# A change to a kernel

A Trainium2 kernel in raw Bass. Each change is traced through the code before it is run; then its result is given, and at the end why.

## The inputs

From the reference program:

~~~python
kernel_name = 'mk_decoder_postln_d2_seqx_r8_c8c1a5'
~~~

The reference program's inputs, by name, type and shape:

~~~text
x: float32 [8, 128, 128]
ctx_768: float32 [8, 120, 96]
L0_attn_W_qkv: float32 [768, 128]
L0_attn_W_proj: float32 [128, 256]
L0_attn_lambda_q1: float32 [8]
L0_attn_lambda_q2: float32 [8]
L0_attn_lambda_k1: float32 [8]
L0_attn_lambda_k2: float32 [8]
L0_xattn_Wq: float32 [128, 128]
L0_xattn_bq: float32 [128]
L0_xattn_Wk: float32 [96, 128]
L0_xattn_bk: float32 [128]
L0_xattn_Wv: float32 [96, 128]
L0_xattn_bv: float32 [128]
L0_ffn_router_w: float32 [128, 8]
L0_ffn_w1: float32 [8, 128, 512]
L0_ffn_w2: float32 [8, 512, 128]
L1_attn_Wqkv: float32 [16, 128, 24]
L1_attn_bqkv: float32 [16, 24]
L1_attn_Wout: float32 [128, 128]
L1_attn_bout: float32 [128]
L1_xattn_w_q: float32 [128, 1024]
L1_xattn_w_kv: float32 [96, 2048]
L1_xattn_w_out: float32 [1024, 128]
L1_xattn_b_out: float32 [128]
L1_ffn_router_w: float32 [128, 16]
L1_ffn_router_b: float32 [16]
L1_ffn_w1: float32 [16, 128, 256]
L1_ffn_b1: float32 [16, 256]
L1_ffn_w2: float32 [16, 256, 128]
L1_ffn_b2: float32 [16, 128]
~~~

## The kernel

This version passes the check below. Parts that the changes do not touch are left out, as marked.

~~~python
from contextlib import ExitStack
import numpy as np
import concourse.bass as bass
from concourse import mybir
F32 = mybir.dt.float32
BF16 = mybir.dt.bfloat16
F32R = mybir.dt.float32r
I32 = mybir.dt.int32
ALU = mybir.AluOpType
ACT = mybir.ActivationFunctionType
AX = mybir.AxisListType
P = 128
B = 8
T = B * P
HALF = T // 2
L = 120
CD = 96
NH = 16
HD = 8
XD = 64
PAIRS = NH // 2
E0 = 8
F0 = 512 // P
E1 = 16
TOPK = 4
F1 = 256 // P
PARTS = 3
QUAD = 32
PIECES = 2
HEAD_BITS = -4096
EPS = 1e-5
RING = 8
LOADS = 3
LEAD = (6, 4, 2, 5, 4)
AHEAD_KEYS = 6
FIRST_KEYS = 2
BIG = -1e30
BANK_M0, BANK_M1, BANK_S, BANK_T, BANK_O = 0, 1, 2, 4, 6
BANK_V, BANK_M = 6, 7
BANK_PART = (BANK_M0, BANK_M1, BANK_O, BANK_O + 1)
C_ID, C_TRI, C_COSQ, C_SINQ, C_COSK, C_SINK, C_CS, C_CT = (P * n for n in range(8))
C_IOTA = 8 * P
C_R8 = C_IOTA + T
C_R16 = C_R8 + B * E0
C_EOFF = C_R16 + B * E1
C_SLOT = C_EOFF + B * E0
C_ALL = C_SLOT + E0
C_PICK = C_ALL
C_HOST = C_PICK + 4 * P
def constant_table():
    t = np.zeros((P, C_HOST), np.float32)
    n = np.arange(P)
    t[:, C_ID:C_ID + P] = np.eye(P)
    t[:, C_TRI:C_TRI + P] = n[:, None] <= n[None, :]
    inv = (1.0 / np.float32(10000.0) ** (np.arange(0, 2 * HD, 2, dtype=np.float32) / np.float32(2 * HD)))
    angle = (n.astype(np.float32)[None, :] * inv.astype(np.float32)[:, None]).astype(np.float32)
    cos, sin = np.tile(np.cos(angle), (NH, 1)), np.tile(np.sin(angle), (NH, 1))
    scale = HD ** -0.5
    t[:, C_COSQ:C_COSQ + P], t[:, C_SINQ:C_SINQ + P] = cos * scale, sin * scale
    t[:, C_COSK:C_COSK + P], t[:, C_SINK:C_SINK + P] = cos, sin
    t[:, C_CS:C_CS + P] = np.where(n[None, :] > n[:, None], BIG, 0.0)
    t[:, C_CT:C_CT + P] = np.where(n[:, None] > n[None, :], BIG, 0.0)
    t[:, C_IOTA:C_IOTA + T] = np.arange(T)[None, :]
    t[:, C_R8:C_R8 + B * E0] = (np.arange(B * E0) % 8 != 0)[None, :]
    t[:, C_R16:C_R16 + B * E1] = (np.arange(B * E1) % E1 != 0)[None, :]
    t[:, C_EOFF:C_EOFF + B * E0] = (np.arange(B * E0) // B * P)[None, :]
    quadrant, of_head, of_batch = n // QUAD, n % 16 // 4, n % 4
    for k in range(4):
        t[:, C_PICK + k * P:C_PICK + (k + 1) * P] = ((of_head == quadrant) & (of_batch == k))[:, None]
    t[:, C_SLOT:C_SLOT + E0] = np.arange(E0)[None, :] * P + n[:, None]
    return t
class Turns:
    def __init__(self, count):
        order = [("s", v, h) for v in range(2) for h in range(2)]
        for n in range(count):
            order += [("t", n, 0), ("t", n, 1)]
            if n + 2 < count:
                order += [("s", n + 2, 0), ("s", n + 2, 1)]
        self.order, self.at = order, {use: p for p, use in enumerate(order)}
    def first_bank(self, kind, v, h):
        return 2 * (self.at[kind, v, h] % 3)
    def earlier(self, kind, v, h):
        p = self.at[kind, v, h]
        return self.order[p - 3] if p >= 3 else None
class Chain:
    def __init__(self, eng, sem):
        self.eng, self.sem, self.n = eng, sem, 0
    def __call__(self, ins):
        ins.then_inc(self.sem, 1)
        self.n = self.n + 1
    def wait(self):
        self.eng.wait_ge(self.sem, self.n)
    def enter(self, i, first, stride):
        self.entered, self.stride = self.n, stride
        self.n = (i - first) * stride + self.entered
    def leave(self, times):
        self.n = self.entered + times * self.stride
def decoder_kernel(nc, d, out):
    with ExitStack() as ctx:
        def sb(name, shape, dt=F32):
            return ctx.enter_context(nc.sbuf_tensor(name, shape, dt))
        def sem(name):
            return ctx.enter_context(nc.semaphore(name))
        ps = ctx.enter_context(nc.psum_tensor("ps", [P, 8, 512], F32))
        con = sb("con", [P, C_ALL])
        identb, trib, onesb, causS, causT = (sb(n, [P, P], BF16) for n in ("identb", "trib", "onesb", "causS", "causT"))
        one = sb("one", [P, 1])
        xres = sb("xres", [P, B, P])
        racc = sb("racc", [P, B, P])
        xT = sb("xT", [P, T])
        ctxT = sb("ctxT", [CD, B * L])
        wqk0 = sb("wqk0", [P, 4, P])
        wv0 = sb("wv0", [P, 2 * P])
        wproj0 = sb("wproj0", [P, 2, P])
        lamin = sb("lamin", [P, 4, HD])
        lams = sb("lams", [P, 8])
        wqB, wkB, wvB = sb("wqB", [P, P]), sb("wkB", [CD, P]), sb("wvB", [CD, P])
        bqB, bkB, bvB = sb("bqB", [P, 1]), sb("bkB", [P, 1]), sb("bvB", [P, P])
        rw0 = sb("rw0", [P, E0])
        with nc.sbuf_tensor("late", [P, 2, 4, HALF], F32R) as late:
            pass
        w1a = sb("w1a", [P, E0, F0 * P])
        w2a = sb("w2a", [P, E0, F0, P])
        before = w2a[:].rearrange("p e f n -> p (e f n)")
        kTB = before[:, 0:960].rearrange("p (a b) -> p a b", a=2)
        vB = before[:, 1024:1024 + B * 132].rearrange("p (b n) -> p b n", b=B)
        wqkD, wvD, woD = sb("wqkD", [P, 2, P]), sb("wvD", [P, P]), sb("woD", [P, P])
        bqkD, bvD, boD = sb("bqkD", [P, 2]), sb("bvD", [P, P]), sb("boD", [P, P])
        boE = sb("boE", [P, P])
        rw1, rb1, b2s = sb("rw1", [P, E1]), sb("rb1", [P, E1]), sb("b2s", [E1, P])
        with nc.sbuf_tensor("near", [P, 2, 4, HALF], F32R) as near:
            pass
        weightsE = sb("weightsE", [P, 2, 16, P])
        pick = sb("pick", [P, 4, P], F32R)
        probs = sb("probs", [P, 2, 16, P])
        outT = sb("outT", [P, 512])
# ... lines 137 to 151 left out
        def area(at, *shape, dt=F32, rows=P):
            n = int(np.prod(shape)) * (2 if dt == BF16 else 4) // 4
            a = arena[0:rows, at:at + n]
            if dt == BF16:
                a = a.bitcast(BF16)
            names = "abcd"[:len(shape)]
            return a.rearrange(f"p ({' '.join(names)}) -> p {' '.join(names)}",
                               **dict(zip(names[1:], shape[1:]))) if len(shape) > 1 else a
# ... lines 160 to 178 left out
        def keys_E(n, half):
            cols = slice(half * 480, (half + 1) * 480)
            if n < 4:
                return kA[:, n, cols]
            if n < AHEAD_KEYS:
                at = 2 * (n - 4) + half
                return kB[:, at] if at < 3 else wqk0[:].rearrange("p a b -> p (a b)")[:, 0:480]
            return kE[:, n - AHEAD_KEYS, cols]
# ... lines 187 to 189 left out
        def vE(n):
            if n < 4:
                return area(9216 + n * T, B, P, rows=L)
            return before[0:L, (n - 4) * T:(n - 3) * T].rearrange("p (b n) -> p b n", b=B)
# ... lines 194 to 199 left out
        ROW = 4 * HALF
        KEYS = PIECES * P * ROW
        stacks = nc.dram_tensor("stacks", [2 * KEYS], F32, kind="Internal")
        ident = con[:, C_ID:C_ID + P]
        fill = onesb[:].unsqueeze(1).to_broadcast([P, 4, P])
        def bank(n, k=1):
            return ps[:, n, :] if k == 1 else ps[:, n:n + k, :].rearrange("p a b -> p (a b)")
        def tiles(ap, n, w):
            return ap[:, 0:n * w].rearrange("p (a b) -> p a b", b=w)
        maxima_bank = bank(BANK_M)[:, 0:P]
        def pair_of(turns, kind, v, h):
            first = turns.first_bank(kind, v, h)
            return ps[:, first:first + 2, :].rearrange("p a (t n) -> p (a t) n", n=P)
        def place(v, count):
            return v // (count // 2), v % (count // 2) // 2, v % 2
        def over(ap, n):
            return ap.unsqueeze(1).to_broadcast([ap.shape[0], n, ap.shape[1]])
        def half_of(ap, half):
            return ap[:, 4 * half:4 * half + 4, :]
        def early(n, k):
            return isinstance(n, int) and n < k
        def late_head(n, count):
            return isinstance(n, int) and n >= count
        def along(ap, n):
            return ap.unsqueeze(2).to_broadcast([ap.shape[0], ap.shape[1], n])
# ... lines 225 to 230 left out
        class Heads:
            def __init__(self, n, turns):
# ... lines 233 to 243 left out
                self.mt = sem(n + "_mt")
                self.mc = sem(n + "_mc")
                self.st = sem(n + "_st")
                self.exp = sem(n + "_exp")
# ... lines 248 to 256 left out
        A, D = Heads("a", 0), Heads("d", NH // RING)
# ... lines 258 to 280 left out
            def load(dst, src, signal):
                sp.dma_start(dst, src).then_inc(signal, 16)
# ... lines 283 to 302 left out
            def load_stacks(a, v, count):
                c, m, half = place(v, count)
                at = 4 * HD * m * ROW + (2 * c + half) * HALF
                slot, signal = v % RING, a.stack[v % RING]
                sp.dma_start(keys_of[slot].bitcast(F32), bass.AP(stacks, KEYS + 4 * HD * m * ROW + at, [[ROW, 8 * HD], [0, 2], [1, HALF]])
                             ).then_inc(signal, 16)
                for p in range(PIECES):
                    sp.dma_start(queries_of[slot][p:P:2, :].bitcast(F32), bass.AP(stacks, p * P * ROW + at, [[ROW, 4 * HD], [0, 2], [1, HALF]])
                                 ).then_inc(signal, 16)
            def heads(a, first, count, total):
                for v in range(first, first + count):
                    if v >= RING:
                        sp.wait_ge(a.st, 2 * (v - RING + 1))
                    load_stacks(a, v, total)
            def keep_queries(c, p):
                sp.dma_start(bass.AP(stacks, p * P * ROW + c * T, [[ROW, P], [1, T]]), rope[:, 2 * c + 1 - p, :]).then_inc(A.kept, 16)
            def keep_keys(c, p):
                sp.dma_start(bass.AP(stacks, KEYS + p * ROW + c * T, [[2 * ROW, P], [1, T]]), rope[:, 4 + 2 * c + 1 - p, :]
                             ).then_inc(A.kept, 16)
# ... lines 322 to 358 left out
            def weights(pair, slot):
                sp.dma_start(wE[:, slot, :], d["wqE"][:, bass.ds(pair * P, P)]).then_inc(e_w[slot], 16)
# ... lines 361 to 370 left out
            def up_weights(e, slot):
                sp.dma_start(w1s[:, slot, :], d["w1b"][bass.ds(e, 1), :, :]).then_inc(g_w1[slot], 16)
                sp.dma_start(b1s[:, slot, :], d["b1"][bass.ds(e, 1), :, :]).then_inc(g_w1[slot], 16)
            def down_weights(e, slot):
                sp.dma_start(w2s[:, slot, :, :], d["w2b"][bass.ds(e, 1), :, :, :]).then_inc(g_w2[slot], 16)
# ... lines 376 to 392 left out
        def _(pool):
            for n, (tile, value) in enumerate((
                    (onesb[:], 1.0), (one[:], 1.0), (mhalf[:], -0.5), (vB[:, :, P:P + 1], 1.0), (vs[:], 0.0),
                    (vs[:, :, :, 16:17], 1.0))):
                nc.gpsimd.memset(tile, value).then_inc(fixed, 1)
                pool.wait_ge(fixed, n + 1)
            pch = Chain(pool, pchain)
            def sum_rotary(n, turn):
                pool.wait_ge(A.mul, turn)
                nc.gpsimd.tensor_tensor(rope[:, 2 * n, :], rope[:, 2 * n, :], rope[:, 2 * n + 1, :],
                                        ALU.subtract if n % 2 == 0 else ALU.add).then_inc(A.full, 1)
            def low_piece(a, n, turn):
                pool.wait_ge(a.hi, turn)
                nc.gpsimd.tensor_tensor(rope[:, 2 * n, :], rope[:, 2 * n, :], rope[:, 2 * n + 1, :], ALU.subtract
                                        ).then_inc(a.qlo, 1)
            def values(a, v, count):
                c, m, half = place(v, count)
                wide = 16 if a is A else 8
                at = 64 * m + (0 if a is A else 8 * c)
                tiles_of = vall[:, 4 * half:4 * half + 4, 64 * m:64 * m + 64].rearrange("p b (j d) -> p j b d", j=4)
                if a is D:
                    tiles_of = tiles_of[:, :, :, 8 * c:8 * c + 8]
                nc.gpsimd.tensor_copy(vs[:, v % 2, :, 0:wide].rearrange("p (j b) d -> p j b d", j=4), tiles_of).then_inc(a.vs, 1)
            def split_maxima(a, v):
                pool.wait_ge(a.mhi, v + 1)
                nc.gpsimd.tensor_tensor(mparts[:, v % 2, :, 16:32], over(negm[:, v % 2, :], 4), mparts[:, v % 2, :, 0:16],
                                        ALU.subtract).then_inc(a.msplit, 1)
            def add_outputs(v):
                c, m, half = place(v, NH)
                pool.wait_ge(A.div, v + 1)
                second = ot[:, half]
                pch(nc.gpsimd.tensor_tensor(second, second, along(lams[:, 5:6].to_broadcast([P, 16]), 16), ALU.mult))
                pch.wait()
                both = oall[:, 4 * half:4 * half + 4, 64 * m:64 * m + 64].rearrange("p b (j d) -> p j b d", j=4)
                nc.gpsimd.tensor_tensor(both, both, second.rearrange("p (j b) d -> p j b d", j=4), ALU.add).then_inc(A.norm, 1)
            def heads(a, count):
                pool.wait_ge(a.vall, 4 if a is A else 2)
                split_maxima(a, 0)
                split_maxima(a, 1)
                for n in range(count + 2):
# ... lines 433 to 436 left out
                    if n + 2 < count:
                        split_maxima(a, n + 2)
                    if a is A and n - 2 >= NH // 2:
                        add_outputs(n - 2)
            sum_rotary(0, 1)
            sum_rotary(1, 2)
            low_piece(A, 0, 2)
            sum_rotary(3, 4)
            low_piece(A, 1, 3)
            low_piece(A, 3, 4)
            def rsqrt(k, half):
                s = slice(4 * half, 4 * half + 4)
                pool.wait_ge(ln_var, 2 * k + half + 1)
                pch(nc.gpsimd.tensor_scalar(rstd[:, s], mv[:, s, 1], EPS, None, ALU.add))
                pch.wait()
                nc.gpsimd.tensor_tensor(rstd[:, s], rstd[:, s], mhalf[:, s], ALU.pow).then_inc(ln_rstd, 1)
            def add_bias(k, bias):
                pool.wait_ge(ln_xT, 2 * k)
                pool.wait_ge(ln_out, 2 * k)
                nc.gpsimd.tensor_tensor(xres[:], xres[:], over(bias[:], B), ALU.add).then_inc(resb, 1)
            heads(A, NH)
            rsqrt(0, 0)
            rsqrt(0, 1)
            pool.wait_ge(ld_x, 16 * 7)
            add_bias(1, bvB)
            rsqrt(1, 0)
            rsqrt(1, 1)
            pool.wait_ge(A.norm, NH // 2)
            nc.gpsimd.memset(vs[:, :, :, 8:9], 1.0).then_inc(fixed, 1)
            pool.wait_ge(fixed, 7)
            rsqrt(2, 0)
            rsqrt(2, 1)
            pool.wait_ge(ld_d, 16 * 11)
            add_bias(3, boD)
            low_piece(D, 0, 1)
            heads(D, PAIRS)
            rsqrt(3, 0)
            rsqrt(3, 1)
            add_bias(4, boE)
            def pair_norm(n, slot):
                for g in range(4):
                    pool.wait_ge(e_rz, n * 4 + g + 1)
                    weights = probs[:, slot, 4 * g:4 * g + 4, 0:L]
                    nc.gpsimd.tensor_tensor(weights, weights, along(rzE[:, slot, 4 * g:4 * g + 4], L), ALU.mult
                                            ).then_inc(e_norm, 1)
            with pool.Fori(0, PAIRS // 2) as i:
                for u in range(2):
                    pair_norm(i * 2 + u, u)
            rsqrt(4, 0)
            rsqrt(4, 1)
            rsqrt(5, 0)
            rsqrt(5, 1)
        @block.tensor
        def _(pe):
            mm = nc.tensor.matmul
            def keep_busy(count, at):
                for _ in range(count):
                    mm(bank(at), onesb[:], fill, start=True, stop=True)
            def free_banks(a, kind, n):
                for h in range(2):
                    old = a.use.earlier(kind, n, h)
                    if old is not None:
                        pe.wait_ge(a.max if old[0] == "s" else a.exp, 2 * old[1] + old[2] + 1)
            def head_banks(a, kind, n, causal, mask):
                free_banks(a, kind, n)
                banks = [bank(a.use.first_bank(kind, n, j // 2) + j % 2) for j in range(4)]
                if causal:
                    for o in banks:
                        mm(tiles(o, 4, P), identb[:], over(mask[:], 4), start=True, stop=False)
                return banks
            def scores(a, n, causal):
                q, k = queries_of[n % RING], keys_of[n % RING]
                banks = head_banks(a, "s", n, causal, causS)
                for b in range(4):
                    cols = slice(b * P, (b + 1) * P)
                    for j in range(4):
                        rows = slice(QUAD * j, QUAD * j + QUAD)
                        last = mm(banks[j][:, cols], q[rows, cols], k[rows, cols], start=not causal, stop=not causal or b == 3)
                        if b == 3 and j % 2 == 1:
                            last.then_inc(a.s, 1)
            def scores_t(a, n, causal):
                q, k = queries_of[n % RING], keys_of[n % RING]
                banks = head_banks(a, "t", n, causal, causT)
                pe.wait_ge(a.mc, n + 1)
                for b in range(4):
                    cols = slice(b * P, (b + 1) * P)
                    for j in range(4):
                        rows = slice(QUAD * j, QUAD * j + QUAD)
                        mm(banks[j][:, cols], k[rows, cols], q[rows, cols], start=not causal, stop=False)
                    for j in range(4):
                        rows = slice(QUAD * j, QUAD * j + QUAD)
                        last = mm(banks[j][:, cols], pick[rows, b, :], mT[rows, n % 2, :], start=False, stop=not causal or b == 3)
                        if b == 3 and j % 2 == 1:
                            last.then_inc(a.st, 1)
            def head_maxima(a, n):
                pe.wait_ge(a.msplit, n + 1)
                if n >= 1:
                    pe.wait_ge(a.mc, n)
                if n >= 3:
                    pe.wait_ge(a.div, n - 2)
                nc.tensor.transpose(maxima_bank, mparts[:, n % 2].rearrange("p a b -> p (a b)"), ident).then_inc(a.mt, 1)
            def head_values(a, n, part):
                if part == 0:
                    pe.wait_ge(a.vs, n + 1)
                    if n >= 1:
                        pe.wait_ge(a.ot, n)
                pe.wait_ge(a.exp, 2 * n + part + 1)
                for t in range(8 * part, 8 * part + 8):
                    j, k = divmod(t, 4)
                    last = mm(bank(BANK_V)[32 * k:32 * k + 32, j * P:(j + 1) * P], vs[:, n % 2, t, :], probs[:, n % 2, t, :],
                              start=True, stop=True)
                if part == 1:
                    last.then_inc(a.pv, 1)
            def head_token(a, n, count):
                pe.wait_ge(a.ot, n + 1)
                pe.wait_ge(a.mc, min(n + 3, count))
                if a is A and n + 2 > FIRST_KEYS:
                    pe.wait_ge(ka_copied, min(n + 2 - FIRST_KEYS, 2 * AHEAD_KEYS))
                if n >= 1:
                    pe.wait_ge(a.div, n)
                for k in range(4):
                    last = nc.tensor.transpose(bank(BANK_M)[:, k * P:(k + 1) * P], outT[:, k * P:(k + 1) * P], ident)
                last.then_inc(a.to, 1)
            def keys_ahead(n, pair, half):
                if pair == 0 and half == 0:
                    pe.wait_ge(ld_d, 16 * 11)
                pe.wait_ge(A.mc, n + 2)
                pe.wait_ge(A.div, n - 1)
                mm(bank(BANK_M)[:, 0:480], wkA[:, pair * P:(pair + 1) * P], ctxT[:, half * 480:(half + 1) * 480],
                   start=True, stop=True).then_inc(ka_made, 1)
            def heads(a, count, causal):
                def loaded(n):
                    pe.wait_ge(a.stack[n % RING], (a.turns + n // RING + 1) * 16 * LOADS)
                for n in range(2):
                    loaded(n)
                    scores(a, n, causal)
                    keep_busy(LEAD[n], BANK_V)
                head_maxima(a, 0)
                keep_busy(LEAD[2], BANK_V)
                for n in range(count + 2):
                    if n < count:
                        scores_t(a, n, causal)
                    if n == 0:
                        keep_busy(LEAD[3], BANK_V)
                    if n >= 2:
                        head_token(a, n - 2, count)
                    if 0 <= n - 1 < count:
                        head_values(a, n - 1, 0)
                    if n + 2 < count:
                        loaded(n + 2)
                        scores(a, n + 2, causal)
                    if n + 1 < count:
                        head_maxima(a, n + 1)
                    if n == 0:
                        keep_busy(LEAD[4], BANK_V)
                    if 0 <= n - 1 < count:
                        head_values(a, n - 1, 1)
                    if a is A and 0 <= n - FIRST_KEYS < 2 * AHEAD_KEYS:
                        keys_ahead(n, *divmod(n - FIRST_KEYS, 2))
            def finish(a, chunks, w):
                keep_busy(5, BANK_T)
                pe.wait_ge(a.norm, PAIRS)
                per = 4 // chunks
                banks = (BANK_S, BANK_S + 1, BANK_T, BANK_T + 1)
                for g in range(B // per):
                    for k in range(per):
                        for c in range(chunks):
                            o = bank(banks[g])[:, (k * chunks + c) * P:(k * chunks + c + 1) * P]
                            last = nc.tensor.transpose(o, oall[:, g * per + k, c * P:(c + 1) * P], ident)
                    last.then_inc(a.post, 1)
                for half in range(2):
                    pe.wait_ge(a.postc, (half + 1) * B // per // 2)
                    for k in range(4):
                        b = 4 * half + k
                        for c in range(chunks):
                            last = mm(bank(BANK_O + half)[:, k * P:(k + 1) * P], oT[:, b, c, :],
                                      w[:, c, :] if chunks == 2 else w[:],
                                      start=c == 0, stop=c == chunks - 1)
                    last.then_inc(a.y, 1)
            def to_feature_half(k, half, first=BANK_M0):
                pe.wait_ge(ln_out, 2 * k + half + 1)
                for j in range(4):
                    last = nc.tensor.transpose(bank(first + half)[:, j * P:(j + 1) * P], xres[:, 4 * half + j, :], ident)
                last.then_inc(ln_tp, 1)
            def to_feature(k):
                for half in range(2):
                    to_feature_half(k, half)
            pe.wait_ge(fixed, 1)
            keep_busy(9, BANK_M0)
            pe.wait_ge(ld_a, 32)
            for t in range(4):
                for half in range(2):
                    if t == 0 and half == 1:
                        pe.wait_ge(ld_h, 16)
                    last = mm(bank(2 * t + half), wqk0[:, t, :], xT[:, half * HALF:(half + 1) * HALF],
                              start=True, stop=True)
                last.then_inc(A.qk, 1)
            pe.wait_ge(ld_b, 16)
            pe.wait_ge(A.mul, 2)
            for g in range(4):
                for k in range(2):
                    b = 2 * g + k
                    last = mm(bank(g)[:, k * 256:(k + 1) * 256], xT[:, b * P:(b + 1) * P], wv0[:], start=True, stop=True)
                last.then_inc(A.vps, 1)
            pe.wait_ge(ld_x, 16 * 7)
            pe.wait_ge(A.mul, 4)
            for half in range(2):
                mm(bank(4 + half)[:, 0:480], wkB[:], ctxT[:, half * 480:(half + 1) * 480],
                   start=True, stop=True).then_inc(bkv, 1)
            for half in range(2):
                for k in range(4):
                    b = 4 * half + k
                    last = mm(bank(6 + half)[0:L, k * P:(k + 1) * P], ctxT[:, b * L:(b + 1) * L], wvB[:],
                              start=True, stop=True)
                last.then_inc(bkv, 1)
            pe.wait_ge(A.vall, 4)
            keep_busy(4, BANK_M0)
            pe.wait_ge(bkvc, 4)
            pe.wait_ge(fixed, 6)
            pe.wait_ge(tables, 5)
            heads(A, NH, causal=False)
            finish(A, 2, wproj0)
            keep_busy(10, BANK_T)
            to_feature(0)
            for half in range(2):
                pe.wait_ge(ln_xT, half + 1)
                mm(bank(BANK_S + half), wqB[:], xT[:, half * HALF:(half + 1) * HALF], start=True, stop=True).then_inc(b_q, 1)
            kb = before[:, 0:960]
            for half in range(2):
                pe.wait_ge(b_qc, half + 1)
                for k in range(4):
                    b = 4 * half + k
                    last = mm(bank(BANK_T + half)[:, k * L:(k + 1) * L], qB[:, b, :], kb[:, b * L:(b + 1) * L],
                              start=True, stop=True)
                last.then_inc(b_s, 1)
            for half in range(2):
                pe.wait_ge(b_exp, half + 1)
                for k in range(4):
                    last = nc.tensor.transpose(bank(BANK_S + half)[0:L, k * P:(k + 1) * P], probs[:, 0, 4 * half + k, 0:L],
                                               ident)
                last.then_inc(b_pt, 1)
            for g, (lo, hi) in enumerate(((0, 3), (3, 6), (6, 8))):
                o = bank((BANK_T, BANK_T + 1, BANK_O + 1)[g])
                pe.wait_ge(b_ptc, 1 if hi <= 4 else 2)
                for b in range(lo, hi):
                    last = mm(o[:, (b - lo) * 129:(b - lo + 1) * 129], probs[0:L, 1, b, :], vB[0:L, b, 0:129],
                              start=True, stop=True)
                last.then_inc(b_pv, 1)
            keep_busy(10, BANK_M1)
            to_feature(1)
            pe.wait_ge(ld_r, 16 * 2)
            for b in range(B):
                pe.wait_ge(ln_xT, 2 + b // 4 + 1)
                last = mm(bank(BANK_S)[:, b * E0:(b + 1) * E0], xT[:, b * P:(b + 1) * P], rw0[:], start=True, stop=True)
            last.then_inc(f_log, 1)
            keep_busy(4, BANK_M0)
            pe.wait_ge(f_one, 2)
            mm(bank(BANK_S + 1)[:, 0:B * E0], trib[:], smb[:, 0, :], start=True, stop=False)
            mm(bank(BANK_S + 1)[:, 0:B * E0], onesb[:], smb[:, 1, :], start=False, stop=True).then_inc(f_cnt, 1)
            pe.wait_ge(f_slot, 1)
            keep_busy(5, BANK_M0)
            pe.wait_ge(f_part, 2)
            pe.wait_ge(f_mid, 2)
            pe.wait_ge(f_hi, 2)
            for b in range(B):
                pe.wait_ge(f_sel, b + 1)
                for half in range(2):
                    for p in range(PARTS):
                        last = mm(bank(BANK_O + half), xpart[:, p, b, :], sel[:, b, half * HALF:(half + 1) * HALF],
                                  start=b == 0 and p == 0, stop=b == B - 1 and p == PARTS - 1)
                if b == B - 1:
                    last.then_inc(f_xin, 1)
            for b in range(B):
                last = mm(bank(BANK_T + b // 4)[:, b % 4 * P:(b % 4 + 1) * P],
                          sm[:, 9, b:b + 1].to_broadcast([P, P]), ident, start=True, stop=True)
                if b % 4 == 3:
                    last.then_inc(f_srow, 1)
            pe.wait_ge(ld_f, 16 * 2)
            for e in range(E0 + 1):
                if e < E0:
# ... lines 717 to 719 left out
                    for f in range(F0):
                        last = mm(bank(BANK_S + e % 2)[:, f * P:(f + 1) * P], w1a[:, e, f * P:(f + 1) * P],
                                  xin[:, e * P:(e + 1) * P], start=True, stop=True)
                    last.then_inc(f_up, 1)
                if e > 0:
# ... lines 725 to 731 left out
            for b in range(B):
                o = bank(BANK_T + b // 4)[:, b % 4 * P:(b % 4 + 1) * P]
                for e in range(E0):
                    if b == 0 and e % 2 == 0:
                        pe.wait_ge(f_epart, e // 2 + 1)
                    for p in range(PARTS):
                        last = mm(o, selT[:, e, b * P:(b + 1) * P], epart[:, p, e, :],
                                  start=e == 0 and p == 0, stop=e == E0 - 1 and p == PARTS - 1)
                if b % 4 == 3:
                    last.then_inc(f_y, 1)
            keep_busy(10, BANK_S)
            to_feature(2)
            def project_values(n, first):
                for half in range(2):
                    if 1 <= n < AHEAD_KEYS:
                        pe.wait_ge(e_vc, 2 * (n - 1) + half + 1)
                    for k in range(4):
                        b = 4 * half + k
                        last = mm(bank(first + half)[0:L, k * P:(k + 1) * P], ctxT[:, b * L:(b + 1) * L],
                                  wvA[:, n * P:(n + 1) * P], start=True, stop=True)
                    last.then_inc(e_v, 1)
            def project_late_keys(k):
                if k > 0:
                    pe.wait_ge(e_kc, 2 * k)
                for half in range(2):
                    mm(bank(BANK_T + half)[:, 0:480], wkL[:, k * P:(k + 1) * P], ctxT[:, half * 480:(half + 1) * 480],
                       start=True, stop=True).then_inc(e_k, 1)
            pe.wait_ge(f_r, 2)
            for t in range(2):
                for half in range(2):
                    pe.wait_ge(ln_xT, 4 + half + 1)
                    last = mm(bank(2 + 2 * t + half), wqkD[:, t, :], xT[:, half * HALF:(half + 1) * HALF],
                              start=True, stop=True)
                last.then_inc(D.qk, 1)
            for half in range(2):
                for k in range(4):
                    b = 4 * half + k
                    last = mm(bank(6 + half)[:, k * P:(k + 1) * P], xT[:, b * P:(b + 1) * P], wvD[:], start=True, stop=True)
                last.then_inc(D.vps, 1)
            pe.wait_ge(e_wv, 32)
# ... lines 772 to 775 left out
            pe.wait_ge(e_vc, 2 * AHEAD_KEYS)
            heads(D, PAIRS, causal=True)
            finish(D, 1, woD)
            def project_queries(n, slot):
                for half in range(2):
                    if n >= 2:
                        pe.wait_ge(e_oc, 2 * (n - 2) + half + 1)
                    mm(bank(BANK_O + half), wE[:, slot, :], xT[:, half * HALF:(half + 1) * HALF],
                       start=True, stop=True).then_inc(e_q, 1)
            def pair_scores(n, slot, half):
                first = (BANK_S, BANK_M0)[half]
# ... lines 787 to 789 left out
                for k in range(4):
                    b = 4 * half + k
                    for j in range(2):
                        rows = slice(XD * j, XD * j + XD)
                        last = mm(bank(first + j)[:, k * L:(k + 1) * L], qE[rows, slot, b, :],
                                  keys_E(n, half)[rows, k * L:(k + 1) * L], start=True, stop=True)
                        if k == 3:
                            last.then_inc(e_s, 1)
            def pair_weights(n, slot, g):
                pe.wait_ge(e_norm, n * 4 + g + 1)
                if n == 0:
                    pe.wait_ge(e_kc, 4)
                if not early(4 * n + g, 2):
                    pe.wait_ge(e_ptc, n * 4 + g - 1)
                for k in range(4):
                    last = nc.tensor.transpose(bank(BANK_T + g % 2)[0:L, k * P:(k + 1) * P],
                                               probs[:, slot, 4 * g + k, 0:L], ident)
                last.then_inc(e_pt, 1)
            def pair_values(n, slot):
                for half in range(2):
                    pe.wait_ge(e_ptc, n * 4 + 2 * half + 2)
                    if n >= 1:
                        pe.wait_ge(e_oc, n * 2 + half - 1)
                    for b in range(4 * half, 4 * half + 4):
                        for j in range(2):
                            last = mm(bank(BANK_O + half)[64 * j:64 * j + 64, b % 4 * P:(b % 4 + 1) * P],
                                      vE(n)[:, b, 64 * j:64 * j + 64], ptE[:, slot, 8 * half + 4 * j + b % 4, :], start=True, stop=True)
                    last.then_inc(e_pv, 1)
            def pair_step(n, slot, turn, last=False):
                if not last:
                    pe.wait_ge(e_w[1 - slot], (turn + slot) * 16)
                    project_queries(n + 1, 1 - slot)
                    if n == 0:
                        project_late_keys(1)
                    pair_scores(n + 1, 1 - slot, 0)
                    pair_scores(n + 1, 1 - slot, 1)
                for g in range(4):
                    pair_weights(n, slot, g)
                pair_values(n, slot)
            pe.wait_ge(D.y, 2)
            for n in range(AHEAD_KEYS, PAIRS):
                project_values(n, (BANK_S, BANK_T)[n - AHEAD_KEYS])
            keep_busy(3, BANK_M0)
            to_feature_half(3, 0)
            keep_busy(2, BANK_M0 + 1)
            to_feature_half(3, 1)
            pe.wait_ge(ln_xT, 8)
# ... lines 837 to 842 left out
            def project_out(at, half, blocks, pairs):
                for k in blocks:
                    b = 4 * half + k
                    for p in pairs:
                        last = mm(bank(at)[:, k * P:(k + 1) * P], otall[:, p, b * P:(b + 1) * P], woE[:, p, :],
                                  start=p == pairs[0], stop=p == pairs[-1])
                return last
            OLDER, NEWER = range(0, PAIRS - 2), range(PAIRS - 2, PAIRS)
# ... lines 851 to 870 left out
            def up_half(e, slot, turn, half):
                pe.wait_ge(g_w1[slot], turn * 32)
                for f in range(F1):
                    u = F1 * half + f
                    if early(e, 2) and e == 1:
                        pe.wait_ge(g_gelu, F1 * 2 * half + f + 1)
                    elif not early(e, 1):
                        pe.wait_ge(g_gelu, e * 4 + u - 3)
                    mm(bank(BANK_S + u), w1s[:, slot, f * P:(f + 1) * P], xT[:, half * HALF:(half + 1) * HALF],
                       start=True, stop=True).then_inc(g_up, 1)
            def up(e, slot, turn):
                for half in range(2):
                    up_half(e, slot, turn, half)
# ... lines 884 to 898 left out
            up_half(1, 1, 1, 0)
            keep_busy(4, BANK_T)
            to_feature_half(4, 1, BANK_O)
            pe.wait_ge(ln_xT, 8 + 2)
            up_half(0, 0, 1, 1)
            for b in range(B):
                last = mm(bank(BANK_O)[:, b * E1:(b + 1) * E1], xT[:, b * P:(b + 1) * P], rw1[:], start=True, stop=True)
            last.then_inc(g_log, 1)
            down(0, 0, 1, first=True)
            up_half(1, 1, 1, 1)
            pe.wait_ge(g_c, 1)
# ... lines 910 to 917 left out
            for half in range(2):
                for k in range(4):
                    b = 4 * half + k
                    last = mm(bank(BANK_O + half)[:, k * P:(k + 1) * P], oT[0:E1, b, 0, :], b2s[:], start=True, stop=True)
                last.then_inc(g_b2, 1)
            pe.wait_ge(g_acc, 2)
            down(1, 1, 1, first=True)
            with pe.Fori(1, E1 // 2 - 1) as i:
                for u in range(2):
# ... lines 927 to 932 left out
        def _(act):
            ach = Chain(act, achain)
            def fn(o, i, f, **kw):
                return nc.scalar.activation(o, i, f, **kw)
            def heads(a, count):
                def exponentials(n, h):
                    act.wait_ge(a.st, 2 * n + h + 1)
                    if h == 0 and n >= 2:
                        act.wait_ge(a.pv, n - 1)
                    fn(probs[:, n % 2, 8 * h:8 * h + 8, :], pair_of(a.use, "t", n, h), ACT.Exp).then_inc(a.exp, 1)
                def copy_maxima(n):
                    act.wait_ge(a.mt, n + 1)
                    fn(mT[:, n % 2, :], maxima_bank, ACT.Copy).then_inc(a.mc, 1)
                def copy_outputs(n):
                    act.wait_ge(a.pv, n + 1)
                    if n >= 1:
                        act.wait_ge(a.to, n)
                    fn(outT[:], bank(BANK_V), ACT.Copy).then_inc(a.ot, 1)
                copy_maxima(0)
                for n in range(count + 1):
# ... lines 953 to 957 left out
                    if n >= 1:
                        copy_outputs(n - 1)
                    if a is A and 0 <= n - FIRST_KEYS < 2 * AHEAD_KEYS:
                        i = n - FIRST_KEYS
                        if i == 0:
                            act.wait_ge(A.kept, 16 * 8)
                        act.wait_ge(ka_made, i + 1)
                        fn(keys_E(i // 2, i % 2), bank(BANK_M)[:, 0:480], ACT.Copy
                           ).then_inc(ka_copied, 1)
            def finish(a, chunks):
                per = 4 // chunks
                banks = (BANK_S, BANK_S + 1, BANK_T, BANK_T + 1)
                for g in range(B // per):
                    act.wait_ge(a.post, g + 1)
                    o = oT[:, g * per:(g + 1) * per, 0:chunks, :]
                    fn(o, bank(banks[g]).rearrange("p (a b c) -> p a b c", b=chunks, c=P), ACT.Copy).then_inc(a.postc, 1)
            def feature_copy(k, half, first=BANK_M0):
                act.wait_ge(ln_tp, 2 * k + half + 1)
                fn(xT[:, half * HALF:(half + 1) * HALF], bank(first + half), ACT.Copy).then_inc(ln_xT, 1)
            def feature_copies(k):
                for half in range(2):
                    feature_copy(k, half)
            def table_of(f):
                ach(fn(lams[:, 7:8], one[:], f))
                ach.wait()
# ... lines 983 to 985 left out
            def values(g):
                act.wait_ge(A.vps, g + 1)
                fn(vall[:, 2 * g:2 * g + 2, :], bank(g).rearrange("p (a b) -> p a b", a=2), ACT.Copy).then_inc(A.vall, 1)
# ... lines 989 to 998 left out
            for half in range(2):
                act.wait_ge(bkv, 2 + half + 1)
                fn(vB[0:L, 4 * half:4 * half + 4, 0:P], tiles(bank(6 + half)[0:L, :], 4, P), ACT.Copy).then_inc(bkvc, 1)
            heads(A, NH)
            finish(A, 2)
# ... lines 1004 to 1008 left out
            for half in range(2):
                act.wait_ge(b_pt, half + 1)
                fn(probs[0:L, 1, 4 * half:4 * half + 4, :], tiles(bank(BANK_S + half)[0:L, :], 4, P), ACT.Copy).then_inc(b_ptc, 1)
            for half in range(2):
                act.wait_ge(ln_out, 2 + half + 1)
# ... lines 1014 to 1027 left out
            def hi_part(q):
                act.wait_ge(f_dn, 2 * q + 2)
                fn(epart[:, 0, 2 * q:2 * q + 2, :], tiles(bank(BANK_PART[q]), 2, P), ACT.Copy).then_inc(f_ehi, 1)
            def mid_part(q):
                act.wait_ge(f_erest, q + 1)
                fn(epart[:, 1, 2 * q:2 * q + 2, :], eout[:, 2 * q:2 * q + 2, :], ACT.Copy).then_inc(f_emid, 1)
# ... lines 1034 to 1047 left out
            def copy_values(n, first):
                for half in range(2):
                    act.wait_ge(e_v, n * 2 + half + 1)
                    fn(vE(n)[:, 4 * half:4 * half + 4, :], tiles(bank(first + half)[0:L, :], 4, P),
                       ACT.Copy).then_inc(e_vc, 1)
            for n in range(AHEAD_KEYS):
# ... lines 1054 to 1056 left out
            def copy_queries(n, slot):
                for half in range(2):
                    act.wait_ge(e_q, n * 2 + half + 1)
                    if n >= 2:
                        act.wait_ge(e_s, 4 * (n - 2) + 2 * half + 2)
                    fn(qE[:, slot, 4 * half:4 * half + 4, :], tiles(bank(BANK_O + half), 4, P),
                       ACT.Copy, scale=XD ** -0.5).then_inc(e_qa, 1)
            def copy_late_keys(k):
                for half in range(2):
                    act.wait_ge(e_k, 2 * k + half + 1)
                    fn(keys_E(AHEAD_KEYS + k, half), bank(BANK_T + half)[:, 0:480], ACT.Copy).then_inc(e_kc, 1)
            def pair_exps(n, slot, g):
                act.wait_ge(e_sub, n * 4 + g + 1)
                tile = probs[:, slot, 4 * g:4 * g + 4, 0:L]
                fn(tile, tile, ACT.Exp).then_inc(e_exp, 1)
            def pair_weights(n, slot, g):
                act.wait_ge(e_pt, n * 4 + g + 1)
                if g == 0 and not early(n, 2):
                    act.wait_ge(e_pv, 2 * (n - 1))
                fn(ptE[:, slot, 4 * g:4 * g + 4, :], tiles(bank(BANK_T + g % 2)[0:L, :], 4, P), ACT.Copy).then_inc(e_ptc, 1)
            def pair_outputs(n, half):
                act.wait_ge(e_pv, n * 2 + half + 1)
                fn(otall[:, n, half * HALF:(half + 1) * HALF], bank(BANK_O + half), ACT.Copy).then_inc(e_oc, 1)
# ... lines 1080 to 1108 left out
            def gelus(e, slot, halves=(0, 1), made=None):
                for half in halves:
                    for f in range(F1):
                        u = F1 * half + f
                        act.wait_ge(g_up, e * 4 + u + 1 if made is None else made + f + 1)
                        if u == 0 and made is None:
                            act.wait_ge(g_dn, e * 2 - 2)
                        fn(hid1[:, slot, f, half * HALF:(half + 1) * HALF], bank(BANK_S + u), ACT.Gelu,
                           bias=b1s[:, slot, f:f + 1]).then_inc(g_gelu, 1)
# ... lines 1118 to 1126 left out
            for half in range(2):
                act.wait_ge(g_ct, half + 1)
                fn(oT[0:E1, 4 * half:4 * half + 4, 0, :], tiles(bank(BANK_O + half)[0:E1, :], 4, P), ACT.Copy).then_inc(g_ctc, 1)
            with act.Fori(1, E1 // 2) as i:
                for u in range(2):
# ... lines 1132 to 1134 left out
        def _(dve):
            dch = Chain(dve, dchain)
            tt, ts, stt = nc.vector.tensor_tensor, nc.vector.tensor_scalar, nc.vector.scalar_tensor_tensor
            def link(ins):
                dch(ins)
                dch.wait()
            def heads(a, count, finish_head):
                def maxima(n, h):
                    dve.wait_ge(a.s, 2 * n + h + 1)
                    if h == 0 and n >= 2:
                        dve.wait_ge(a.msplit, n - 1)
                    nc.vector.tensor_reduce(negm[:, n % 2, 8 * h:8 * h + 8], pair_of(a.use, "s", n, h), AX.X, ALU.max,
                                            negate=True).then_inc(a.max, 1)
                def high_maxima(n):
                    dve.wait_ge(a.max, 2 * n + 2)
                    if n >= 2:
                        dve.wait_ge(a.mt, n - 1)
                    ts(mparts[:, n % 2, :, 0:16].bitcast(I32), over(negm[:, n % 2, :], 4).bitcast(I32), HEAD_BITS, None,
                       ALU.bitwise_and).then_inc(a.mhi, 1)
                for n in range(-2, count + 2):
# ... lines 1155 to 1160 left out
            def finish_a(v, slot):
                c, m, half = place(v, NH)
                dve.wait_ge(A.to, v + 1)
                o = tiles(bank(BANK_M), 16, 32)
                link(nc.vector.reciprocal(rz[:], o[:, :, 16]))
                if c == 0:
# ... lines 1167 to 1173 left out
            def finish_d(v, slot):
                c, m, half = place(v, PAIRS)
                dve.wait_ge(D.to, v + 1)
                o = tiles(bank(BANK_M), 16, 32)
                link(nc.vector.reciprocal(rz[:], o[:, :, 8]))
                to = oall[:, 4 * half:4 * half + 4, 64 * m:64 * m + 64].rearrange("p b (j d) -> p j b d", j=4)
                tt(to[:, :, :, 8 * c:8 * c + 8], o[:, :, 0:8].rearrange("p (j b) d -> p j b d", j=4),
                   along(rz[:], 8).rearrange("p (j b) d -> p j b d", j=4), ALU.mult).then_inc(D.div, 1)
            def high_piece(a, n):
                return ts(rope[:, 2 * n + 1, :].bitcast(I32), rope[:, 2 * n, :].bitcast(I32), HEAD_BITS, None, ALU.bitwise_and
                          ).then_inc(a.hi, 1)
            def low_keys(a, n, turn):
                dve.wait_ge(a.hi, turn)
                tt(rope[:, 2 * n, :], rope[:, 2 * n, :], rope[:, 2 * n + 1, :], ALU.subtract).then_inc(a.klo, 1)
            def ln_stats(k, half):
                s = range(4 * half, 4 * half + 4)
                for b in s:
                    dch(nc.vector.bn_stats(bst[:, b, :], racc[:, b, :]))
                dch.wait()
                for b in s:
                    last = nc.vector.bn_aggr(mv[:, b, :], bst[:, b, :])
                    if b < s[-1]:
                        dch(last)
                last.then_inc(ln_var, 1)
            def ln_apply(k, half):
                s = range(4 * half, 4 * half + 4)
                dve.wait_ge(ln_rstd, 2 * k + half + 1)
                for b in s:
                    last = ts(xres[:, b, :], racc[:, b, :], mv[:, b, 0:1], rstd[:, b:b + 1], ALU.subtract, ALU.mult)
                    if b < s[-1]:
                        dch(last)
                last.then_inc(ln_out, 1)
            dve.wait_ge(ld_c, 16)
            def rotary(n, t0, cos, sin):
                mine, other = (t0, t0 + 2) if n % 2 == 0 else (t0 + 2, t0)
                for k, (at, table) in enumerate(((mine, cos), (other, sin))):
                    last = tt(rope[:, 2 * n + k, :].rearrange("p (a b) -> p a b", b=P),
                              bank(at, 2).rearrange("p (a b) -> p a b", b=P), over(con[:, table:table + P], B), ALU.mult)
                    if k == 0:
                        dch(last)
                last.then_inc(A.mul, 1)
            def rotate(n):
                dve.wait_ge(A.qk, 2 if n < 2 else 4)
                rotary(n, 0 if n < 2 else 4, *((C_COSQ, C_SINQ) if n < 2 else (C_COSK, C_SINK)))
# ... lines 1218 to 1239 left out
            for half in range(2):
                dve.wait_ge(A.y, half + 1)
                link(tt(half_of(racc, half), tiles(bank(BANK_O + half), 4, P), half_of(xres, half), ALU.add))
                ln_stats(0, half)
            ln_apply(0, 0)
            ln_apply(0, 1)
            for half in range(2):
                dve.wait_ge(b_q, half + 1)
                ts(qB[:, 4 * half:4 * half + 4, :], tiles(bank(BANK_S + half), 4, P), bqB[:, 0:1], float(P) ** -0.5,
                   ALU.add, ALU.mult).then_inc(b_qc, 1)
            for half in range(2):
                dve.wait_ge(b_s, half + 1)
                s = tiles(bank(BANK_T + half), 4, L)
                nc.vector.tensor_reduce(negm[:, 0, 4 * half:4 * half + 4], s, AX.X, ALU.max).then_inc(b_max, 1)
                dve.wait_ge(b_max, half + 1)
# ... lines 1255 to 1257 left out
            for g, (lo, hi) in enumerate(((0, 3), (3, 6), (6, 8))):
                o = tiles(bank((BANK_T, BANK_T + 1, BANK_O + 1)[g]), hi - lo, 129)
                dve.wait_ge(b_pv, g + 1)
                link(nc.vector.reciprocal(rz[:, lo:hi], o[:, :, P]))
# ... lines 1262 to 1278 left out
            def by_token(n):
                return sm[:, n, 0:B * E0].rearrange("p (b e) -> p b e", e=E0)
            def by_expert(ap):
                return ap.rearrange("p (e b) -> p b e", b=B)
            logits = tiles(bank(BANK_S), B, E0)
            dve.wait_ge(f_log, 1)
            link(nc.vector.tensor_reduce(sm[:, 5, 0:B], logits, AX.X, ALU.max))
# ... lines 1286 to 1311 left out
            for q in range(E0 // 2):
                two = slice(2 * q, 2 * q + 2)
                dve.wait_ge(f_ehi, q + 1)
                tt(eout[:, two, :], tiles(bank(BANK_PART[q]), 2, P), epart[:, 0, two, :], ALU.subtract).then_inc(f_erest, 1)
                dve.wait_ge(f_emid, q + 1)
                tt(epart[:, 2, two, :], eout[:, two, :], epart[:, 1, two, :], ALU.subtract).then_inc(f_epart, 1)
# ... lines 1318 to 1338 left out
            for half in range(2):
                dve.wait_ge(D.vps, half + 1)
                tt(vall[:, 4 * half:4 * half + 4, 0:P], tiles(bank(6 + half), 4, P), over(bvD[:], 4), ALU.add).then_inc(D.vall, 1)
            heads(D, PAIRS, finish_d)
            dve.wait_ge(resb, 2)
            for half in range(2):
                dve.wait_ge(D.y, half + 1)
                link(tt(half_of(racc, half), tiles(bank(BANK_O + half), 4, P), half_of(xres, half), ALU.add))
                ln_stats(3, half)
            ln_apply(3, 0)
            ln_apply(3, 1)
            def pair_maxima(n, slot):
                if not early(n, 2):
                    dve.wait_ge(e_pt, 4 * (n - 1))
                for g in range(4):
                    dve.wait_ge(e_s, n * 4 + g + 1)
                    s = tiles(bank((BANK_S, BANK_S + 1, BANK_M0, BANK_M0 + 1)[g]), 4, L)
                    nc.vector.tensor_reduce(negm[:, slot, 4 * g:4 * g + 4], s, AX.X, ALU.max).then_inc(e_max, 1)
                    dve.wait_ge(e_max, n * 4 + g + 1)
                    tt(probs[:, slot, 4 * g:4 * g + 4, 0:L], s, along(negm[:, slot, 4 * g:4 * g + 4], L),
                       ALU.subtract).then_inc(e_sub, 1)
            def pair_sums(n, slot):
                if not early(n, 2):
                    dve.wait_ge(e_norm, 4 * (n - 1))
                for g in range(4):
                    r = rzE[:, slot, 4 * g:4 * g + 4]
                    dve.wait_ge(e_exp, n * 4 + g + 1)
                    link(nc.vector.tensor_reduce(r, probs[:, slot, 4 * g:4 * g + 4, 0:L], AX.X, ALU.add))
                    nc.vector.reciprocal(r, r).then_inc(e_rz, 1)
# ... lines 1368 to 1378 left out
            for half in range(2):
                if half == 0:
                    dve.wait_ge(e_y, 1)
                    link(tt(half_of(racc, 0), tiles(bank(BANK_M0), 4, P), half_of(xres, 0), ALU.add))
                    dve.wait_ge(e_y, 2)
                    link(tt(half_of(racc, 0), tiles(bank(BANK_S), 4, P), half_of(racc, 0), ALU.add))
                else:
                    dve.wait_ge(e_y, 3)
                    link(tt(half_of(racc, 1), tiles(bank(BANK_M1), 4, P), half_of(xres, 1), ALU.add))
                ln_stats(4, half)
                ln_apply(4, half)
            def b16(n):
                return sm[:, n, :].rearrange("p (b e) -> p b e", e=E1)
            dve.wait_ge(g_log, 1)
            link(tt(b16(5), tiles(bank(BANK_O), B, E1), over(rb1[:], B), ALU.add))
            top = sm[:, 9, 0:B * 8].rearrange("p (b k) -> p b k", k=8)
            for b in range(B):
# ... lines 1396 to 1412 left out
            for half in range(2):
                dve.wait_ge(g_b2, half + 1)
                tt(half_of(racc, half), tiles(bank(BANK_O + half), 4, P), half_of(xres, half), ALU.add).then_inc(g_acc, 1)
            def accumulate(e, slot, half):
                banks = (BANK_M0, BANK_O)[slot]
                dve.wait_ge(g_dn, e * 2 + half + 1)
                dve.wait_ge(g_acc, e * 2 + half + 1)
                for k in range(4):
                    b = 4 * half + k
                    last = stt(racc[:, b, :], bank(banks + half)[:, k * P:(k + 1) * P],
                               sm[:, 11, bass.ds(b * E1 + e, 1)], racc[:, b, :], ALU.mult, ALU.add)
                    if k < 3:
                        dch(last)
                last.then_inc(g_acc, 1)
# ... lines 1427 to 1444 left out
def kernel(**inputs):
# ... lines 1446 to 1451 left out
    def pair_order(w):
        n = w.shape[1]
        return w.reshape(PAIRS, 2, n, HD).transpose(2, 0, 3, 1).reshape(n, P)
# ... lines 1455 to 1483 left out
    for name, v in arrays.items():
        v = np.ascontiguousarray(v)
        feed[f"in_{name}"] = v
        d[name] = nc.dram_tensor(f"in_{name}", v.shape, mybir.dt.from_np(v.dtype), kind="ExternalInput").ap()
    out = nc.dram_tensor("out", (P, B, P), F32, kind="ExternalOutput").ap()
# ... lines 1489 to 1492 left out
~~~

## The check

Each version is built for the chip and then run in the instruction-level simulator with its race detector on. The run must end, and the outputs must be finite and agree with the reference within bounds. A version can fail by a data race, a semaphore race, a deadlock, NaN or inf, wrong values, a read of memory that it has not written, or a refusal by the build. The simulator fills memory that was never written with NaN and refuses most reads of bytes that still belong to an earlier tile. The race detector takes semaphore waits and drains, with what follows from them, as order. Queue order serves between TensorE's matmuls and transposes, except in the row-tile case below; on another engine it does not order a compute instruction's write after an earlier compute instruction's read, whatever the distance. It also counts as data races, when nothing orders them, two engines on one PSUM bank and 32-partition quadrant, reads included; two matmuls from different row tiles of one tiling mode into one bank and quadrant; and two Pool instructions in which different Q7 cores both read or both write the same 16 partitions, the cores being counted from each operand's start partition. A wait on an engine's compute instruction covers its earlier compute instructions. Most reads of SBUF or PSUM bytes last written under another tensor's name are refused, padding included.

## Change 1, to the kernel above

~~~diff
--- before.py
+++ after.py
@@ -33,7 +33,8 @@
 LOADS = 3
 LEAD = (6, 4, 2, 5, 4)
 AHEAD_KEYS = 6
-FIRST_KEYS = 2
+FIRST_KEYS = 3
+DENSE = (4, 3) + (2,) * 12 + (2, 2)
 BIG = -1e30
 BANK_M0, BANK_M1, BANK_S, BANK_T, BANK_O = 0, 1, 2, 4, 6
 BANK_V, BANK_M = 6, 7
@@ -540,6 +541,8 @@
                     pe.wait_ge(a.vs, n + 1)
                     if n >= 1:
                         pe.wait_ge(a.ot, n)
+                    if a is A:
+                        keep_busy(DENSE[n], BANK_V)
                 pe.wait_ge(a.exp, 2 * n + part + 1)
                 for t in range(8 * part, 8 * part + 8):
                     j, k = divmod(t, 4)
@@ -591,6 +594,10 @@
                         keep_busy(LEAD[4], BANK_V)
                     if 0 <= n - 1 < count:
                         head_values(a, n - 1, 1)
+                    if a is A and n == 1:
+                        pe.wait_ge(a.mc, 3)
+                        for _ in range(3):
+                            mm(tiles(bank(BANK_M), 4, P)[:, 1:4, :], onesb[:], over(onesb[:], 3), start=True, stop=True)
                     if a is A and 0 <= n - FIRST_KEYS < 2 * AHEAD_KEYS:
                         keys_ahead(n, *divmod(n - FIRST_KEYS, 2))
             def finish(a, chunks, w):
~~~

### Trace

1. Hunks.
- `FIRST_KEYS` 2 to 3, new `DENSE` with 16 entries: shifts `keys_ahead`, its ScalarE copy and the `ka_copied` wait; bank 7 (`BANK_M`), `ka_made`, `ka_copied`, `A.mc`, `A.div`.
- `head_values` part 0: filler matmuls into bank 6 (`BANK_V`) for A.
- `heads` at n = 1: wait `a.mc >= 3`, three filler matmuls into columns 128..511 of bank 7.

2. Index and operands. `head_values` gets heads 0..15 and `DENSE` has 2 + 12 + 2 = 16 entries. The new matmul writes a [128, 3, 128] fp32 view, 384 columns in one bank, from bf16 `onesb` and its broadcast; both inputs are SBUF. `onesb` is memset first and covered by `pe.wait_ge(fixed, 6)`.

3. Fillers in bank 6: who reads it? `copy_outputs(n)` reads `bank(BANK_V)` after `a.pv >= n + 1` and increments `a.ot`. The fillers for head n follow `pe.wait_ge(a.ot, n)`, so the copy of head n-1 is complete. `a.pv` reaches n+1 only on the last matmul of part 1, issued later; the Trainium skill, "TensorE: Matmul & The Clock Gate", states that matmuls start and end in program order. Both sides are ordered.

4. Do the fillers spoil values? They come before part 0. Parts 0 and 1 write t = 0..15 with `start=True`, that is 4 quadrants by 4 column blocks, overwriting the whole bank. No filler lies between the parts except `keep_busy(LEAD[4])` at n = 0, when no part has run.

5. Row tiles next to the fillers. The value matmuls read `vs` and `probs` from partition 0 over 128 rows and differ only in output quadrant. The 32-row score matmuls write banks `2 * (at % 3) + j % 2`, 0..5. Banks 6 and 7 see no second row tile.

6. Can `a.mc >= 3` be met at n = 1? `head_maxima(a, 2)` is issued earlier in that trip, making `mt` = 3. ScalarE's loop body is partly left out, so the trip of `copy_maxima(2)` is not printed. In the passing code `keys_ahead(2, ...)` waited `A.mc >= 4`, and `head_token(0)` waits `a.mc >= 3` at n = 2, after `scores_t(2)`. Could the copy sit behind something needing `scores_t(2)`? `scores_t(2)` opens with `pe.wait_ge(a.mc, 3)` before any matmul that increments `st`, and is the next TensorE work after the inserted lines. Its earlier part is `free_banks` waits only, with `causal=False`. So `mc` = 3 depends on nothing TensorE issues after the new wait.

7. Bank 7 fillers against readers. `copy_maxima(0..2)` are complete at `mc >= 3`. The next ScalarE read, `copy_maxima(3)`, needs `mt >= 4` from `head_maxima(3)` at n = 2, later in the queue. `finish_a(0)` needs `A.to >= 1` from `head_token(0)`, also later, and its four transposes overwrite all 512 columns. Nothing accumulates on the fillers.

8. Counts with `FIRST_KEYS` = 3. TensorE loop: n = 0..17, `keys_ahead` at n = 3..14, i = 0..11. ScalarE loop: n = 0..16, copies at n = 3..14. All twelve are made and copied.

9. `keys_ahead(n)` write to bank 7. It waits `A.mc >= n + 2` and `A.div >= n - 1`. At n = 3: `mc >= 5` follows `head_maxima(4)` of this trip, `div >= 2` covers `finish_a(1)`. At n = 14: `mc >= 16`, reachable since `head_maxima(15)` is issued at n = 14 (15 < 16) and 16 is the total; `div >= 13` follows `head_token(12)`. One more shift would exceed the count; this one fits exactly.

10. Next write after each key copy. `head_token(h)` runs at loop n = h+2. h = 1: 3 > 3 false, and no key matmul has been issued. h = 2 (loop 4): `ka_copied >= 1`, covering i = 0 from loop 3. h = 13 (loop 15): min(12, 12), covering i = 11 from loop 14. `head_maxima` and `keys_ahead` follow `head_token` in the trip and inherit that wait.

11. ScalarE key copy against VectorE on bank 7. The copy waits `ka_made`, which follows `div >= n - 1`; the next `finish_a` needs `to` from the `head_token` that waited on `ka_copied`. The reads never overlap.

12. Cycle check. ScalarE trip n: `copy_outputs(n - 1)` needs `pv >= n` and `to >= n - 1`, both from TensorE trip n; the key copy needs `ka_made` from the end of trip n. TensorE trip n+1 first runs `scores_t(n+1)`, needing `mc >= n + 2`, already demanded by `keys_ahead(n)`. `head_token` then needs `ot >= n` and the key copy, both from ScalarE trip n. At n = 14 the printed waits give the same pattern. `A.kept` and `ld_d` remain tied to i = 0.

13. Destinations of the copies. `keys_E` targets are written one trip later, still before `finish(A)` on ScalarE, so earlier readers of `wqk0` lie further back.

14. Weighing. No printed line shows a fault. The riskiest new access is the bank 7 filler against `copy_maxima(2)`, closed by `pe.wait_ge(a.mc, 3)`; next is the bank 6 filler, closed by `pe.wait_ge(a.ot, n)`. The left-out ScalarE and VectorE loop lines leave some doubt about a hang at n = 14. The version is expected to pass.

Verdict before the run: it passes the check (chance of passing: 85 in 100).

### Result

The version passed the check.

## Why change 1 passed

A near version failed with a data race:

~~~text
PsumBankConflict: PSUM bank conflict (core 0): Activation READ(ps) and the earlier PE WRITE(ps) both use PSUM bank 7, partitions 0-31, and nothing orders them: the earlier instruction is PE instruction #214 and engine Activation is only synchronized with PE instructions through #203.
Prior Instruction I-807 :  PE Matmult out=[dt.float32@ps_set+3712:[[4096, 128], [1, 384]]] in=[dt.bfloat16@onesb_set:[[128, 128], [0, 3], [1, 128]], dt.bfloat16@onesb_set:[[128, 128], [1, 128]]] start_tensor_calc=True stop_tensor_calc=True tile_size=(128, 128) tile_position=(0, 0) 
[cut]
~~~

From that version to this one:

~~~diff
--- before.py
+++ after.py
@@ -596,4 +596,5 @@
                         head_values(a, n - 1, 1)
                     if a is A and n == 1:
+                        pe.wait_ge(a.mc, 3)
                         for _ in range(3):
                             mm(tiles(bank(BANK_M), 4, P)[:, 1:4, :], onesb[:], over(onesb[:], 3), start=True, stop=True)
~~~

The weakest place is the new filler at `n == 1`, three matmuls into bank 7 (`BANK_M`) shortly after `head_maxima(a, 2)` has raised `a.mt` to 3. That increment releases ScalarE's `copy_maxima(2)`, which reads `maxima_bank`, columns 0..127 of the same bank. `pe.wait_ge(a.mc, 3)` holds the fillers until that copy has completed.

The near version lacks only this wait. I-807 writes `ps_set+3712`, which is 7 × 512 + 128, over 384 columns from `onesb`: the filler. The message cuts off the Activation read; it is likely `copy_maxima(2)`. The columns are disjoint, yet the rule counts bank and quadrant. The Trainium skill, "PSUM — Partial Sum Buffer", states that two engines on one bank and 32-partition quadrant collide even at different addresses, and the message agrees.

The wait cannot hang, since `scores_t(2)` demands the same count next. Later bank 7 readers need `a.mt >= 4`, `A.to >= 1` or `ka_made >= 1`, raised by TensorE instructions behind the fillers. From head 1 on, the bank 6 fillers follow `pe.wait_ge(a.ot, n)`; before those of head 0 no `copy_outputs` has run. With `FIRST_KEYS = 3` the last `keys_ahead` runs at n = 14 and waits `A.mc >= 16`, exactly the total; a value of 4 would ask for 17 (not run). The simulator pass settles nothing about the chip.

The trace in hindsight. Step 3 gives the wait `pe.wait_ge(a.ot, n)` to every head, while the code skips it for head 0, where no earlier `copy_outputs` exists. Steps 6 and 7 decided it: they tied `pe.wait_ge(a.mc, 3)` to `copy_maxima(2)` on bank 7, and step 14 named that access as the riskiest. The trace did not state that the filler's columns are disjoint from the copy's and collide regardless, which is what the near run shows. Steps 6 and 12 rested partly on left-out ScalarE and VectorE loop lines, step 5 on the unprinted shape of `vs`, and step 13 on the unprinted layout of `kA` and `kB`. The pass settles, for the simulator, the doubt about a hang at n = 14.

To carry over. When filler matmuls are added into unused columns of a PSUM bank, find every ScalarE or VectorE read of that bank that an earlier TensorE increment has already released, and check that something before the fillers orders TensorE behind that read, such as a wait on its own semaphore or on a later compute instruction of its engine; disjoint columns give no protection.
